# Finer hand-off of the first token transposes to the high-part rounding, with the work split between VectorE and ScalarE, and a reordered ScalarE start-up

A Trainium2 kernel in raw Bass, reviewed for correctness before it was run.

## The reference

~~~python
import numpy as np
import jax
import jax.numpy as jnp
def _softmax(x, axis=-1):
    return jax.nn.softmax(x, axis=axis)
def _gelu(x):
    return jax.nn.gelu(x, approximate=True)
def _silu(x):
    return jax.nn.silu(x)
def _sigmoid(x):
    return jax.nn.sigmoid(x)
def _layernorm(x, axis=-1, eps=1e-05):
    m = jnp.mean(x, axis=axis, keepdims=True)
    v = jnp.var(x, axis=axis, keepdims=True)
    return (x - m) / jnp.sqrt(v + eps)
def _scatter_add(tgt, idx, src, axis=0):
    return tgt.at[idx].add(src)
def _segment_sum(src, seg, n):
    return jax.ops.segment_sum(src, seg, n)
kernel_name = 'mk_cond_resid_d1_seqx_r8_4de8da'
def setup_inputs(seed: int=0):
    np.random.seed(seed)
    _w = jnp.asarray
    def _rec_inputs():
        import jax
        import jax.numpy as jnp
        _rk = jax.random.key(seed)
        x = -0.0005207 + 1.001 * jax.random.normal(jax.random.fold_in(_rk, 1), (8, 128, 128), jnp.float32)
        _lenS = 128 - jax.random.randint(jax.random.fold_in(_rk, 7), (8,), 0, max(1, 128 // 4) + 1, jnp.int32)
        _lenS2 = 128 - jax.random.randint(jax.random.fold_in(_rk, 8), (8,), 0, max(1, 128 // 4) + 1, jnp.int32)
        fside_Bx8_0 = jax.random.uniform(jax.random.fold_in(_rk, 11), (8, 8), jnp.float32, 0.0, 0.556406)
        condB_sharedgateprob = jax.random.uniform(jax.random.fold_in(_rk, 12), (8,), jnp.float32, 0.0, 0.794948)
        return (x, fside_Bx8_0, condB_sharedgateprob)
    x, fside_Bx8_0, condB_sharedgateprob = _rec_inputs()
    def _L0_cond_setup():
        import jax, jax.numpy as jnp
        import numpy as np
        E, B, S, D, F = (8, 2, 128, 128, 512)
        key = jax.random.key(seed)
        ks = jax.random.split(key, 9)
        sc_d = 1.0 / np.sqrt(D)
        sc_f = 1.0 / np.sqrt(F)
        hidden_states = jax.random.normal(ks[0], (B, S, D), dtype=jnp.float32)
        gating_probs = jax.nn.softmax(jax.random.normal(ks[1], (B, E), dtype=jnp.float32), axis=-1)
        shared_gate_prob = jax.nn.sigmoid(jax.random.normal(ks[2], (B, 1), dtype=jnp.float32))
        Wg = jax.random.normal(ks[3], (E, D, F), dtype=jnp.float32) * sc_d
        Wu = jax.random.normal(ks[4], (E, D, F), dtype=jnp.float32) * sc_d
        Wd = jax.random.normal(ks[5], (E, F, D), dtype=jnp.float32) * sc_f
        Sg = jax.random.normal(ks[6], (D, F), dtype=jnp.float32) * sc_d
        Su = jax.random.normal(ks[7], (D, F), dtype=jnp.float32) * sc_d
        Sd = jax.random.normal(ks[8], (F, D), dtype=jnp.float32) * sc_f
        return {'hidden_states': hidden_states, 'gating_probs': gating_probs, 'shared_gate_prob': shared_gate_prob, 'Wg': Wg, 'Wu': Wu, 'Wd': Wd, 'Sg': Sg, 'Su': Su, 'Sd': Sd}
    _L0_cond_all = _L0_cond_setup()
    _L0_cond_in = {k: v for k, v in _L0_cond_all.items() if k in ('Wg', 'Wu', 'Wd', 'Sg', 'Su', 'Sd')}
    del _L0_cond_all
    return {'x': x, 'fside_Bx8_0': fside_Bx8_0, 'condB_sharedgateprob': condB_sharedgateprob, 'L0_cond_Wg': _L0_cond_in['Wg'], 'L0_cond_Wu': _L0_cond_in['Wu'], 'L0_cond_Wd': _L0_cond_in['Wd'], 'L0_cond_Sg': _L0_cond_in['Sg'], 'L0_cond_Su': _L0_cond_in['Su'], 'L0_cond_Sd': _L0_cond_in['Sd']}
def reference(x, fside_Bx8_0, condB_sharedgateprob, L0_cond_Wg, L0_cond_Wu, L0_cond_Wd, L0_cond_Sg, L0_cond_Su, L0_cond_Sd):
    import jax
    import jax.numpy as jnp
    def _L0_cond_ref(hidden_states, gating_probs, shared_gate_prob, Wg, Wu, Wd, Sg, Su, Sd):
        import jax, jax.numpy as jnp
        import numpy as np
        E, B, S, D, F = (8, 2, 128, 128, 512)
        h = hidden_states
        g = jnp.einsum('bsd,edf->ebsf', h, Wg)
        u = jnp.einsum('bsd,edf->ebsf', h, Wu)
        expert_outs = jnp.einsum('ebsf,efd->ebsd', jax.nn.silu(g) * u, Wd)
        expert_output = jnp.einsum('be,ebsd->bsd', gating_probs, expert_outs)
        shared = jnp.einsum('bsf,fd->bsd', jax.nn.silu(h @ Sg) * (h @ Su), Sd)
        sg = shared_gate_prob[:, :, None]
        return (1.0 - sg) * expert_output + sg * shared
    x = x + _L0_cond_ref(x, fside_Bx8_0, condB_sharedgateprob[:, None], L0_cond_Wg, L0_cond_Wu, L0_cond_Wd, L0_cond_Sg, L0_cond_Su, L0_cond_Sd)
    return x
_drawn_inputs = setup_inputs
def setup_inputs(seed=0):
    import zlib
    import numpy as np
    out = dict(_drawn_inputs(seed))
    spreads = {}
    factors = {}
    for name, (base, spread) in spreads.items():
        noise = np.random.default_rng([zlib.crc32(name.encode()), seed]).standard_normal(out[name].shape)
        drawn = base * np.exp(spread * noise) if base else spread * noise
        out[name] = jnp.asarray(drawn.astype(out[name].dtype))
    for name, factor in factors.items():
        out[name] = (out[name] * factor).astype(out[name].dtype)
    return out
~~~

## The kernel before

This version passed the check below.

~~~python
from contextlib import ExitStack
import concourse.bass as bass
from concourse import mybir
FP32 = mybir.dt.float32
FP32R = mybir.dt.float32r
BF16 = mybir.dt.bfloat16
ALU = mybir.AluOpType
ACT = mybir.ActivationFunctionType
P = 128
HALVES = 2
LAG = 2
BANKS = 2
HB = 4
BLK = 32
NAT = [(0, 0), (0, 1), (1, 0), (2, 0)]
GATE, UP, DOWN = range(3)
DMA = 16
WARM_UP = 6
WARM_BETWEEN = 2
def build(nc, x, gates, shared_gate, Wg, Wu, Wd, Sg, Su, Sd, out):
    B, S, D = x.shape
    E, _, F = Wg.shape
    assert S == P and D == P and F % P == 0
    NF = F // P
    UNITS = NF * HALVES
    HBATCH = B // HALVES
    N = HBATCH * S
    NQ = N // P
    PER = P // HBATCH
    HALF_N = N // 2
    HALF_Q = NQ // 2
    MID = (E - 2) // 2
    LAST = (E + 1) * UNITS - 1
    PREPARE = [("slice", 0), ("half", 0)] + [("slice", n) for n in range(1, NF)] + [("half", 1)]
    FIRST_PREPARE = [("slice", 0), ("slice", 1), ("half", 0), ("slice", 2), ("half", 1), ("slice", 3)]
    assert E % 2 == 0 and NF == 4 and UNITS % HB == 0 and UNITS % BANKS == 0 and NQ == 4
    assert LAG == BANKS and HB > LAG and UNITS == LAG + len(PREPARE)
    ctx = ExitStack()
    with ctx:
        def sbuf(name, shape, dtype):
            return ctx.enter_context(nc.sbuf_tensor(name, shape, dtype))
        def sem(name):
            return ctx.enter_context(nc.semaphore(name))
        x_nat = sbuf("x_nat", [P, NQ, D], FP32)
        x_blk = sbuf("x_blk", [P, N], FP32)
        x_t = sbuf("x_t", [P, HALVES, N], FP32)
        x_hi = sbuf("x_hi", [P, HALVES, N], FP32R)
        x_lo = sbuf("x_lo", [P, HALVES, N], FP32R)
        xs = sbuf("xs", [P, HALVES, N], FP32)
        xs_hi = [sbuf(f"xs_hi{i}", [P, HALVES, N], FP32R) for i in range(2)]
        xs_lo = [sbuf(f"xs_lo{i}", [P, HALVES, N], FP32R) for i in range(2)]
        w_raw = [sbuf(f"w_raw{i}", [P, 3, NF, P], FP32) for i in range(2)]
        w_hi = [sbuf(f"w_hi{i}", [P, 3, NF, P], FP32R) for i in range(2)]
        w_lo = [sbuf(f"w_lo{i}", [P, 3, NF, P], FP32R) for i in range(2)]
        silu = [sbuf(f"silu{i}", [P, N], FP32) for i in range(BANKS)]
        h_hi = [sbuf(f"h_hi{i}", [P, N], FP32R) for i in range(HB)]
        h_lo = [sbuf(f"h_lo{i}", [P, N], FP32R) for i in range(HB)]
        h_last = sbuf("h_last", [P, N], FP32)
        gates_sb = sbuf("gates_sb", [P, B, E], FP32)
        not_sg = sbuf("not_sg", [P, B], FP32)
        coef = sbuf("coef", [P, E + 1, B], FP32)
        ident = sbuf("ident", [P, P], FP32)
        table = sbuf("table", [P, 1], FP32)
        base_t = sbuf("base_t", [P, HALVES, N], FP32)
        y_t = sbuf("y_t", [P, HALVES, N], FP32)
        y_blk = sbuf("y_blk", [P, N], FP32)
        out_sb = sbuf("out_sb", [P, NQ, D], FP32)
        def banks(name, n):
            return [ctx.enter_context(nc.psum_tensor(f"{name}{i}", [P, N], FP32)) for i in range(n)]
        y_ps = banks("y_ps", HALVES)
        g_ps = banks("g_ps", BANKS)
        u_ps = banks("u_ps", BANKS)
        h_ps = banks("h_ps", BANKS)
        first_ps = [y_ps[0], h_ps[0]]
        nat_ps = [g_ps[1], u_ps[0], y_ps[0]]
        first_x_loaded = [sem(f"first_x_loaded{i}") for i in range(2)]
        second_x_loaded = sem("second_x_loaded")
        sg_loaded = sem("sg_loaded")
        gates_loaded = sem("gates_loaded")
        first_w_loaded = [[sem(f"first_w_loaded{k}_{i}") for i in range(2)] for k in (GATE, UP)]
        first_down_loaded = sem("first_down_loaded")
        w_loaded = [sem(f"w_loaded{i}") for i in range(2)]
        ident_zeroed = sem("ident_zeroed")
        ident_built = sem("ident_built")
        one_minus = sem("one_minus")
        coef_ready = sem("coef_ready")
        x_transposed = sem("x_transposed")
        x_hi_done = [sem(f"x_hi_done{i}") for i in range(3)]
        first_gate_hi = sem("first_gate_hi")
        x_lo_done = sem("x_lo_done")
        x_t_done = sem("x_t_done")
        x1_turned = sem("x1_turned")
        first_act_hi = sem("first_act_hi")
        first_dve_hi = sem("first_dve_hi")
        first_dve_lo = sem("first_dve_lo")
        first_pool_lo = sem("first_pool_lo")
        base_scaled = sem("base_scaled")
        base_done = sem("base_done")
        xs_done = sem("xs_done")
        xs_hi_done = sem("xs_hi_done")
        xs_lo_done = sem("xs_lo_done")
        w_hi_done = sem("w_hi_done")
        w_lo_done = sem("w_lo_done")
        gate_done = sem("gate_done")
        up_done = sem("up_done")
        silu_done = sem("silu_done")
        hidden_done = sem("hidden_done")
        h_hi_done = sem("h_hi_done")
        h_lo_done = sem("h_lo_done")
        down_done = sem("down_done")
        y0_ready = sem("y0_ready")
        y0_turned = sem("y0_turned")
        y1_ready = sem("y1_ready")
        nat_done = sem("nat_done")
        nat_copied = [sem(f"nat_copied{p}") for p in range(3)]
        blocks_stored = [sem(f"blocks_stored{c}") for c in range(P // BLK)]
        out_stored = [sem(f"out_stored{k}") for k in range(2)]
        x_view = x.rearrange("b s d -> (b s) d").rearrange("(h p q) d -> h p q d", h=HALVES, q=NQ)
        out_view = out.rearrange("b s d -> (b s) d").rearrange("(h p q) d -> h p q d", h=HALVES, q=NQ)
        def in_slices(w):
            return w.rearrange("d (n j) -> d n j", j=P)
        def in_rows(w):
            return w.rearrange("(n p) d -> p n d", p=P)
        def f32(t):
            return t.bitcast(FP32)
        def tokens(t):
            return t.rearrange("p (q b r) -> p q b r", q=NQ, b=HBATCH)
        def by_batch(c):
            return c.unsqueeze(1).unsqueeze(3).to_broadcast([P, NQ, HBATCH, PER])
        def load_slices(queue, k, w, i):
            some = slice(i * NF // 2, (i + 1) * NF // 2)
            queue.dma_start(w_raw[0][:, k, some, :], in_slices(w)[:, some, :]).then_inc(first_w_loaded[k][i], DMA)
        def sync_program(sp):
            def load_tokens(i):
                some = slice(i * HALF_Q, (i + 1) * HALF_Q)
                sp.dma_start(x_nat[:, some, :], x_view[0][:, some, :]).then_inc(first_x_loaded[i], DMA)
            load_tokens(0)
            load_tokens(1)
            load_slices(sp, UP, Su, 0)
            for c in range(P // BLK):
                of = x_view[1][:, :, c * BLK:(c + 1) * BLK].rearrange("(s j) q d -> j q s d", j=BLK)
                sp.dma_start(x_blk[c * BLK:(c + 1) * BLK, :].rearrange("j (q s d) -> j q s d", q=NQ, d=BLK), of)\
                  .then_inc(second_x_loaded, DMA)
            sp.dma_start(w_raw[0][:, DOWN, :, :], in_rows(Sd)).then_inc(first_down_loaded, DMA)
            def load_expert(r, buf):
                sp.dma_start(w_raw[buf][:, GATE, :, :], in_slices(Wg[r])).then_inc(w_loaded[buf], DMA)
                sp.dma_start(w_raw[buf][:, UP, :, :], in_slices(Wu[r])).then_inc(w_loaded[buf], DMA)
                sp.dma_start(w_raw[buf][:, DOWN, :, :], in_rows(Wd[r])).then_inc(w_loaded[buf], DMA)
            load_expert(0, 1)
            sp.dma_start(coef[:, E, :], shared_gate.partition_broadcast(P)).then_inc(sg_loaded, DMA)
            sp.dma_start(gates_sb[:, :, :], gates.partition_broadcast(P)).then_inc(gates_loaded, DMA)
            sp.wait_ge(first_act_hi, 2)
            sp.wait_ge(first_gate_hi, 1)
            sp.wait_ge(first_dve_hi, 2)
            sp.wait_ge(first_dve_lo, 1)
            sp.wait_ge(first_pool_lo, 5)
            load_expert(1, 0)
            with sp.Fori(0, E // 2 - 1) as i:
                sp.wait_ge(w_lo_done, 2 * NF * i + NF)
                load_expert(2 * i + 2, 1)
                sp.wait_ge(w_lo_done, 2 * NF * i + 2 * NF)
                load_expert(2 * i + 3, 0)
            sp.wait_ge(y0_turned, 1)
            for c in range(P // BLK):
                to = out_view[0][:, :, c * BLK:(c + 1) * BLK].rearrange("(s j) q d -> j q s d", j=BLK)
                sp.dma_start(to, y_blk[c * BLK:(c + 1) * BLK, :].rearrange("j (q s d) -> j q s d", q=NQ, d=BLK))\
                  .then_inc(blocks_stored[c], DMA)
            sp.wait_ge(nat_copied[0], 1)
            sp.dma_start(out_view[1][:, 0:HALF_Q, :], out_sb[:, 0:HALF_Q, :]).then_inc(out_stored[0], DMA)
            for c in range(P // BLK):
                sp.wait_ge(blocks_stored[c], DMA)
            sp.wait_ge(out_stored[0], DMA)
            sp.wait_ge(out_stored[1], DMA)
        def gpsimd_program(pool):
            pool.memset(ident[:, :], 0.0).then_inc(ident_zeroed, 1)
            pool.wait_ge(ident_zeroed, 1)
            pool.affine_select(out=ident[:, :], in_=ident[:, :], compare_op=ALU.not_equal, fill=1.0,
                               base=0, pattern=[[-1, P]], channel_multiplier=1).then_inc(ident_built, 1)
            def first_lo(k, n, m):
                pool.tensor_tensor(w_lo[0][:, k, n:m, :], w_raw[0][:, k, n:m, :],
                                   f32(w_hi[0][:, k, n:m, :]), ALU.subtract).then_inc(first_pool_lo, 1)
            pool.wait_ge(first_act_hi, 1)
            first_lo(GATE, 2, 4)
            pool.wait_ge(first_act_hi, 2)
            first_lo(UP, 0, 2)
            pool.wait_ge(first_dve_hi, 1)
            first_lo(UP, 2, 4)
            pool.wait_ge(first_dve_hi, 2)
            first_lo(DOWN, 0, 1)
            first_lo(DOWN, 1, 4)
            def scale(e, h):
                c = coef[:, e - 1, h * HBATCH:(h + 1) * HBATCH]
                pool.tensor_tensor(tokens(xs[:, h, :]), tokens(x_t[:, h, :]), by_batch(c), ALU.mult)\
                    .then_inc(xs_done, 1)
            def slice_lo(n, buf, slices_before):
                pool.wait_ge(w_hi_done, slices_before + n + 1)
                pool.tensor_tensor(w_lo[buf][:, :, n, :], w_raw[buf][:, :, n, :],
                                   f32(w_hi[buf][:, :, n, :]), ALU.subtract).then_inc(w_lo_done, 1)
            def half_lo(h, buf, halves_before):
                pool.wait_ge(xs_hi_done, halves_before + h + 1)
                pool.tensor_tensor(xs_lo[buf][:, h, :], xs[:, h, :], f32(xs_hi[buf][:, h, :]),
                                   ALU.subtract).then_inc(xs_lo_done, 1)
            def prepare(e, buf, halves_before, slices_before):
                for h in range(HALVES):
                    pool.wait_ge(xs_hi_done, halves_before - HALVES + h + 1)
                    pool.wait_ge(xs_lo_done, halves_before - HALVES + h + 1)
                    scale(e, h)
                for kind, n in PREPARE:
                    if kind == "slice":
                        slice_lo(n, buf, slices_before)
                    else:
                        half_lo(n, buf, halves_before)
            slice_lo(0, 1, 0)
            pool.wait_ge(coef_ready, 1)
            pool.wait_ge(x_t_done, 2)
            pool.wait_ge(x1_turned, 1)
            for h in range(HALVES):
                scale(1, h)
            slice_lo(1, 1, 0)
            half_lo(0, 1, 0)
            slice_lo(2, 1, 0)
            half_lo(1, 1, 0)
            slice_lo(3, 1, 0)
            with pool.Fori(0, E // 2 - 1) as i:
                for q in range(2):
                    prepare(2 * i + 2 + q, q, 2 * HALVES * i + HALVES * (q + 1),
                            2 * NF * i + NF * (q + 1))
            prepare(E, 0, HALVES * (E - 1), NF * (E - 1))
            for h in range(HALVES):
                pool.wait_ge(base_scaled, h + 1)
                pool.tensor_tensor(base_t[:, h, :], base_t[:, h, :], x_t[:, h, :], ALU.add)\
                    .then_inc(base_done, 1)
        def scalar_program(act):
            load_slices(act, GATE, Sg, 0)
            load_slices(act, GATE, Sg, 1)
            load_slices(act, UP, Su, 1)
            act.activation(table[:, :], nc.const_aps.tensor(1.0, [P, 1], FP32), ACT.Silu)
            def first_hi(k, n, m):
                act.wait_ge(first_w_loaded[k][n // 2], DMA)
                act.activation(w_hi[0][:, k, n:m, :], w_raw[0][:, k, n:m, :], ACT.Copy)\
                   .then_inc(first_act_hi, 1)
            act.wait_ge(first_w_loaded[GATE][0], DMA)
            act.activation(w_hi[0][:, GATE, 0:2, :], w_raw[0][:, GATE, 0:2, :], ACT.Copy).then_inc(first_gate_hi, 1)
            act.wait_ge(x_transposed, 2)
            act.activation(x_hi[:, 0, HALF_N:N], first_ps[1][:, 0:HALF_N], ACT.Copy).then_inc(x_hi_done[1], 1)
            def first_x_t(i):
                act.wait_ge(x_lo_done, i + 1)
                act.activation(x_t[:, 0, i * HALF_N:(i + 1) * HALF_N], first_ps[i][:, 0:HALF_N], ACT.Copy)\
                   .then_inc(x_t_done, 1)
            first_hi(GATE, 2, 4)
            first_x_t(0)
            first_hi(UP, 0, 2)
            first_x_t(1)
            def second_x_hi():
                act.wait_ge(x1_turned, 1)
                act.activation(x_hi[:, 1, :], x_t[:, 1, :], ACT.Copy).then_inc(x_hi_done[2], 1)
            def xs_hi_half(h, buf, halves_before):
                act.wait_ge(xs_done, halves_before + h + 1)
                act.activation(xs_hi[buf][:, h, :], xs[:, h, :], ACT.Copy).then_inc(xs_hi_done, 1)
            def w_hi_slice(n, buf, loads):
                act.wait_ge(w_loaded[buf], 3 * DMA * loads)
                act.activation(w_hi[buf][:, :, n, :], w_raw[buf][:, :, n, :], ACT.Copy)\
                   .then_inc(w_hi_done, 1)
            def silu_of(n, k):
                act.wait_ge(gate_done, n + 1)
                act.activation(silu[k % BANKS][:, :], g_ps[k % BANKS][:, :], ACT.Silu)\
                   .then_inc(silu_done, 1)
            def hidden_hi(n, k):
                act.wait_ge(hidden_done, n + 1)
                act.activation(h_hi[k % HB][:, :], h_ps[k % BANKS][:, :], ACT.Copy)\
                   .then_inc(h_hi_done, 1)
            def split_next(k, buf, halves_before, loads, order=PREPARE):
                kind, n = order[k - LAG]
                if kind == "slice":
                    w_hi_slice(n, buf, loads)
                else:
                    xs_hi_half(n, buf, halves_before)
            def routed_units(base, nxt):
                for k in range(UNITS):
                    silu_of(base + k, k)
                    if nxt is not None and k == LAG:
                        act.wait_ge(down_done, base)
                    if nxt is not None and k >= LAG:
                        split_next(k, *nxt)
                    if nxt is not None or k < UNITS - 1:
                        hidden_hi(base + k, k)
            for k in range(BANKS):
                silu_of(k, k)
            second_x_hi()
            hidden_hi(0, 0)
            hidden_hi(1, 1)
            for k in range(BANKS, UNITS):
                silu_of(k, k)
                split_next(k, 1, 0, 1, FIRST_PREPARE)
                hidden_hi(k, k)
            with act.Fori(0, E // 2 - 1) as i:
                base = 2 * UNITS * i + UNITS
                routed_units(base, (0, 2 * HALVES * i + HALVES, i + 1))
                routed_units(base + UNITS, (1, 2 * HALVES * i + 2 * HALVES, i + 2))
            routed_units((E - 1) * UNITS, (0, (E - 1) * HALVES, E // 2))
            routed_units(E * UNITS, None)
            act.wait_ge(nat_done, 1)
            act.activation(out_sb[:, 0:HALF_Q, :],
                           nat_ps[0][:, 0:HALF_N].rearrange("p (q d) -> p q d", q=HALF_Q), ACT.Copy)\
               .then_inc(nat_copied[0], 1)
            act.wait_ge(nat_done, 3)
            act.activation(out_sb[:, NQ - 1, :], nat_ps[2][:, 0:D], ACT.Copy).then_inc(nat_copied[2], 1)
            act.wait_ge(nat_copied[1], 1)
            act.wait_ge(nat_copied[2], 1)
            act.dma_start(out_view[1][:, HALF_Q:NQ, :], out_sb[:, HALF_Q:NQ, :]).then_inc(out_stored[1], DMA)
        def vector_program(dve):
            def first_hi(k, n, m):
                dve.tensor_copy(w_hi[0][:, k, n:m, :], w_raw[0][:, k, n:m, :]).then_inc(first_dve_hi, 1)
            dve.wait_ge(x_transposed, 1)
            dve.tensor_copy(x_hi[:, 0, 0:HALF_N], first_ps[0][:, 0:HALF_N]).then_inc(x_hi_done[0], 1)
            dve.wait_ge(first_gate_hi, 1)
            dve.tensor_tensor(w_lo[0][:, GATE, 0:2, :], w_raw[0][:, GATE, 0:2, :],
                              f32(w_hi[0][:, GATE, 0:2, :]), ALU.subtract).then_inc(first_dve_lo, 1)
            for i in range(2):
                cols = slice(i * HALF_N, (i + 1) * HALF_N)
                dve.wait_ge(x_hi_done[i], 1)
                dve.tensor_tensor(x_lo[:, 0, cols], first_ps[i][:, 0:HALF_N], f32(x_hi[:, 0, cols]),
                                  ALU.subtract).then_inc(x_lo_done, 1)
            dve.wait_ge(first_w_loaded[UP][1], DMA)
            first_hi(UP, 2, 4)
            dve.wait_ge(second_x_loaded, DMA * (P // BLK))
            dve.transpose(x_t[:, 1, :], x_blk[:, :]).then_inc(x1_turned, 1)
            def hidden(n, k, first=False, to=None):
                dve.wait_ge(silu_done, n + 1)
                dve.wait_ge(up_done, n + 1)
                if not first:
                    dve.wait_ge(h_lo_done, n - BANKS + 1)
                dve.tensor_tensor((to or h_ps[k % BANKS])[:, :], silu[k % BANKS][:, :], u_ps[k % BANKS][:, :],
                                  ALU.mult).then_inc(hidden_done, 1)
            def hidden_lo(n, k):
                dve.wait_ge(h_hi_done, n + 1)
                dve.tensor_tensor(h_lo[k % HB][:, :], h_ps[k % BANKS][:, :], f32(h_hi[k % HB][:, :]),
                                  ALU.subtract).then_inc(h_lo_done, 1)
            def scale_base(h):
                dve.wait_ge(down_done, NF * (h + 1))
                c = coef[:, E, h * HBATCH:(h + 1) * HBATCH]
                dve.tensor_tensor(tokens(base_t[:, h, :]), tokens(y_ps[h][:, :]), by_batch(c), ALU.mult)\
                   .then_inc(base_scaled, 1)
            def factors():
                dve.wait_ge(sg_loaded, DMA)
                dve.tensor_scalar(not_sg[:, :], coef[:, E, :], -1.0, 1.0, ALU.mult, ALU.add)\
                   .then_inc(one_minus, 1)
                dve.wait_ge(gates_loaded, DMA)
                dve.wait_ge(one_minus, 1)
                dve.tensor_tensor(coef[:, 0:E, :].rearrange("p e b -> p b e"), gates_sb[:, :, :],
                                  not_sg[:, :].unsqueeze(2).to_broadcast([P, B, E]), ALU.mult)\
                   .then_inc(coef_ready, 1)
            dve.wait_ge(x_t_done, 2)
            hidden(0, 0, first=True)
            dve.wait_ge(first_down_loaded, DMA)
            first_hi(DOWN, 0, 4)
            hidden(1, 1, first=True)
            hidden_lo(0, 0)
            hidden_lo(1, 1)
            dve.wait_ge(x_hi_done[2], 1)
            dve.tensor_tensor(x_lo[:, 1, :], x_t[:, 1, :], f32(x_hi[:, 1, :]), ALU.subtract)\
               .then_inc(x_lo_done, 1)
            hidden(2, 2)
            factors()
            hidden_lo(2, 2)
            hidden(3, 3)
            for k in range(4, UNITS):
                hidden(k, k)
                hidden_lo(k - 1, k - 1)
            for k in range(UNITS):
                hidden(UNITS + k, k)
                hidden_lo(UNITS + k - 1, (k - 1) % UNITS)
                if k == 0:
                    scale_base(0)
                if k == 3:
                    scale_base(1)
            with dve.Fori(2, E) as e:
                for k in range(UNITS):
                    hidden(UNITS * e + k, k)
                    hidden_lo(UNITS * e + k - 1, (k - 1) % UNITS)
            for k in range(UNITS - 1):
                hidden(UNITS * E + k, k)
                hidden_lo(UNITS * E + k - 1, (k - 1) % UNITS)
                if k == NF + 1:
                    dve.wait_ge(down_done, LAST + 1 - NF)
                    dve.wait_ge(base_done, 1)
                    dve.tensor_tensor(y_t[:, 0, :], y_ps[0][:, :], base_t[:, 0, :], ALU.add)\
                       .then_inc(y0_ready, 1)
                if k == NF + 2:
                    dve.wait_ge(y0_ready, 1)
                    dve.transpose(y_blk[:, :], y_t[:, 0, :]).then_inc(y0_turned, 1)
            hidden_lo(LAST - 1, UNITS - 2)
            hidden(LAST, UNITS - 1, to=h_last)
            dve.wait_ge(down_done, LAST)
            dve.wait_ge(base_done, 2)
            for i in range(2):
                cols = slice(i * HALF_N, (i + 1) * HALF_N)
                dve.tensor_tensor(y_t[:, 1, cols], y_ps[1][:, cols], base_t[:, 1, cols], ALU.add)\
                   .then_inc(y1_ready, 1)
            dve.wait_ge(nat_done, 2)
            dve.tensor_copy(out_sb[:, HALF_Q, :], nat_ps[1][:, 0:D]).then_inc(nat_copied[1], 1)
        def tensor_program(pe):
            def warm(cols):
                pe.matmul(u_ps[1][:, 0:cols], nc.const_aps.tensor(1.0, [P, P], BF16),
                          nc.const_aps.tensor(1.0, [P, cols], BF16), start=True, stop=True)
            for _ in range(WARM_UP):
                warm(N)
            warm(HALF_N)
            pe.wait_ge(ident_built, 1)
            def down(n, k, buf, begin=False):
                f, h = k % NF, k // NF
                hi, lo = w_hi[buf][:, DOWN, f, :], w_lo[buf][:, DOWN, f, :]
                pe.wait_ge(h_hi_done, n + 1)
                pe.matmul(y_ps[h][:, :], lo, h_hi[k % HB][:, :], start=begin, stop=False,
                          skip_group_check=True)
                pe.matmul(y_ps[h][:, :], hi, h_hi[k % HB][:, :], start=False, stop=False,
                          skip_group_check=True)
                pe.wait_ge(h_lo_done, n + 1)
                pe.matmul(y_ps[h][:, :], hi, h_lo[k % HB][:, :], start=False,
                          stop=f == NF - 1, skip_group_check=True)\
                  .then_inc(down_done, 1)
            for i in range(2):
                pe.wait_ge(first_x_loaded[i], DMA)
                for q in range(HALF_Q):
                    last = pe.transpose(first_ps[i][:, q * P:(q + 1) * P], x_nat[:, i * HALF_Q + q, :],
                                        ident[:, :])
                last.then_inc(x_transposed, 1)
                if i == 0:
                    for _ in range(WARM_BETWEEN):
                        warm(HALF_N)
            pe.wait_ge(first_gate_hi, 1)
            for i in range(2):
                cols = slice(i * HALF_N, (i + 1) * HALF_N)
                pe.wait_ge(x_hi_done[i], 1)
                for f in range(BANKS):
                    pe.matmul(g_ps[f][:, cols], w_hi[0][:, GATE, f, :], x_hi[:, 0, cols], start=i == 0,
                              stop=False, skip_group_check=True)
                pe.wait_ge(first_dve_lo, 1)
                for f in range(BANKS):
                    pe.matmul(g_ps[f][:, cols], w_lo[0][:, GATE, f, :], x_hi[:, 0, cols], start=False,
                              stop=False, skip_group_check=True)
            pe.wait_ge(x_lo_done, 2)
            for f in range(BANKS):
                pe.matmul(g_ps[f][:, :], w_hi[0][:, GATE, f, :], x_lo[:, 0, :], start=False, stop=True,
                          skip_group_check=True).then_inc(gate_done, 1)
            pe.wait_ge(first_act_hi, 2)
            for f in range(BANKS):
                pe.matmul(u_ps[f][:, :], w_hi[0][:, UP, f, :], x_hi[:, 0, :], start=True, stop=False,
                          skip_group_check=True)
            for f in range(BANKS):
                pe.matmul(u_ps[f][:, :], w_hi[0][:, UP, f, :], x_lo[:, 0, :], start=False, stop=False,
                          skip_group_check=True)
            pe.wait_ge(first_pool_lo, 2)
            for f in range(BANKS):
                pe.matmul(u_ps[f][:, :], w_lo[0][:, UP, f, :], x_hi[:, 0, :], start=False, stop=True,
                          skip_group_check=True).then_inc(up_done, 1)
            def first_gate(k):
                f, h = k % NF, k // NF
                g = g_ps[k % BANKS]
                if k == NF:
                    pe.wait_ge(x_hi_done[2], 1)
                    pe.wait_ge(x_lo_done, 3)
                pe.wait_ge(silu_done, k - BANKS + 1)
                pe.wait_ge(first_act_hi, 1)
                pe.matmul(g[:, :], w_hi[0][:, GATE, f, :], x_hi[:, h, :], start=True, stop=False)
                pe.matmul(g[:, :], w_hi[0][:, GATE, f, :], x_lo[:, h, :], start=False, stop=False)
                pe.wait_ge(first_pool_lo, 1)
                pe.matmul(g[:, :], w_lo[0][:, GATE, f, :], x_hi[:, h, :], start=False, stop=True)\
                  .then_inc(gate_done, 1)
            def first_up(k):
                f, h = k % NF, k // NF
                u = u_ps[k % BANKS]
                pe.wait_ge(hidden_done, k - BANKS + 1)
                pe.wait_ge(first_dve_hi, 1)
                pe.matmul(u[:, :], w_hi[0][:, UP, f, :], x_hi[:, h, :], start=True, stop=False)
                pe.matmul(u[:, :], w_hi[0][:, UP, f, :], x_lo[:, h, :], start=False, stop=False)
                pe.wait_ge(first_pool_lo, 3)
                pe.matmul(u[:, :], w_lo[0][:, UP, f, :], x_hi[:, h, :], start=False, stop=True)\
                  .then_inc(up_done, 1)
            first_gate(LAG)
            first_gate(LAG + 1)
            for k in range(LAG, UNITS):
                if k > LAG + 1:
                    first_gate(k)
                first_up(k)
                pe.wait_ge(first_dve_hi, 2)
                pe.wait_ge(first_pool_lo, 4 if k == LAG else 5)
                if k == LAG:
                    pe.wait_ge(x_t_done, 1)
                down(k - LAG, k - LAG, 0, begin=(k - LAG) % NF == 0)
            def routed_expert(base, buf, halves_before, slices_before, first=False):
                for k in range(UNITS):
                    f, h = k % NF, k // NF
                    g, u = g_ps[k % BANKS], u_ps[k % BANKS]
                    if h == 0:
                        pe.wait_ge(w_lo_done, slices_before + f + 1)
                    if f == 0:
                        pe.wait_ge(xs_lo_done, halves_before + h + 1)
                    pe.wait_ge(silu_done, base + k - BANKS + 1)
                    hi, lo = w_hi[buf][:, GATE, f, :], w_lo[buf][:, GATE, f, :]
                    pe.matmul(g[:, :], hi, x_hi[:, h, :], start=True, stop=False)
                    pe.matmul(g[:, :], hi, x_lo[:, h, :], start=False, stop=False)
                    pe.matmul(g[:, :], lo, x_hi[:, h, :], start=False, stop=True).then_inc(gate_done, 1)
                    pe.wait_ge(hidden_done, base + k - BANKS + 1)
                    hi, lo = w_hi[buf][:, UP, f, :], w_lo[buf][:, UP, f, :]
                    pe.matmul(u[:, :], hi, xs_hi[buf][:, h, :], start=True, stop=False)
                    pe.matmul(u[:, :], hi, xs_lo[buf][:, h, :], start=False, stop=False)
                    pe.matmul(u[:, :], lo, xs_hi[buf][:, h, :], start=False, stop=True)\
                      .then_inc(up_done, 1)
                    begin = first and k >= LAG and (k - LAG) % NF == 0
                    if begin:
                        pe.wait_ge(base_scaled, (k - LAG) // NF + 1)
                    down(base + k - LAG, (k - LAG) % UNITS, buf if k >= LAG else 1 - buf, begin=begin)
            routed_expert(UNITS, 1, 0, 0, first=True)
            with pe.Fori(0, MID) as i:
                for q in range(2):
                    routed_expert(2 * UNITS * i + UNITS * (q + 2), q,
                                  2 * HALVES * i + HALVES * (q + 1), 2 * NF * i + NF * (q + 1))
            routed_expert(E * UNITS, 0, HALVES * (E - 1), NF * (E - 1))
            down(LAST - 1, UNITS - 2, 0)
            pe.wait_ge(hidden_done, LAST + 1)
            def natural(q):
                bank, at = NAT[q]
                pe.matmul(nat_ps[bank][:, at * D:(at + 1) * D], h_last[:, q * P:(q + 1) * P],
                          w_raw[0][:, DOWN, NF - 1, :], start=at == 0, stop=False, skip_group_check=True)
            def rest(q):
                bank, at = NAT[q]
                return pe.matmul(nat_ps[bank][:, at * D:(at + 1) * D], y_t[:, 1, q * P:(q + 1) * P], ident[:, :],
                                 start=False, stop=True, is_transpose=True, skip_group_check=True)
            natural(0)
            natural(1)
            natural(2)
            pe.wait_ge(y1_ready, 1)
            rest(0)
            rest(1).then_inc(nat_done, 1)
            pe.wait_ge(y0_ready, 1)
            natural(3)
            pe.wait_ge(y1_ready, 2)
            rest(2).then_inc(nat_done, 1)
            rest(3).then_inc(nat_done, 1)
        sync_program(nc.sync)
        gpsimd_program(nc.gpsimd)
        scalar_program(nc.scalar)
        vector_program(nc.vector)
        tensor_program(nc.tensor)
_INS = ["x", "fside_Bx8_0", "condB_sharedgateprob", "L0_cond_Wg", "L0_cond_Wu", "L0_cond_Wd",
        "L0_cond_Sg", "L0_cond_Su", "L0_cond_Sd"]
def kernel(**inputs):
    import numpy as _np
    import concourse.bacc as _bacc
    from concourse import mybir as _mybir
    from concourse.bass_utils import run_bass_kernel_spmd as _run
    nc = _bacc.Bacc("TRN2", target_bir_lowering=False, num_devices=1)
    arrays, args = {}, []
    for name in _INS:
        a = _np.ascontiguousarray(inputs[name])
        arrays[f"in_{name}"] = a
        args.append(nc.dram_tensor(f"in_{name}", a.shape, _mybir.dt.from_np(a.dtype),
                                   kind="ExternalInput").ap())
    shape = arrays["in_x"].shape
    out = nc.dram_tensor("out", shape, _mybir.dt.float32, kind="ExternalOutput").ap()
    build(nc, *args, out)
    r = _run(nc, [arrays], core_ids=[0])
    return r.results[0]["out"]
~~~

## The change

The change shortens the start of the kernel, where the first half of the tokens is transposed on TensorE and rounded to its FP32R high part. Each of the four transposes now signals `x_transposed`, so VectorE can round the first 128 columns as soon as they exist, while ScalarE rounds the next 128 and later the second half. `x_hi_done[0]` then counts two pieces, and its consumers wait for `X_HI_OPS[0]`. ScalarE fits the rounding of `GATE` slices 2 to 4 into the gap before the last transposes and moves the `UP` rounding ahead of the `x_t` copies; one warm-up matmul is dropped.

~~~diff
--- before.py
+++ after.py
@@ -15,9 +15,10 @@
 NAT = [(0, 0), (0, 1), (1, 0), (2, 0)]
 GATE, UP, DOWN = range(3)
 DMA = 16
 WARM_UP = 6
-WARM_BETWEEN = 2
+WARM_BETWEEN = 1
+X_HI_OPS = [2, 1]
 def build(nc, x, gates, shared_gate, Wg, Wu, Wd, Sg, Su, Sd, out):
     B, S, D = x.shape
     E, _, F = Wg.shape
     assert S == P and D == P and F % P == 0
@@ -240,17 +241,19 @@
                 act.activation(w_hi[0][:, k, n:m, :], w_raw[0][:, k, n:m, :], ACT.Copy)\
                    .then_inc(first_act_hi, 1)
             act.wait_ge(first_w_loaded[GATE][0], DMA)
             act.activation(w_hi[0][:, GATE, 0:2, :], w_raw[0][:, GATE, 0:2, :], ACT.Copy).then_inc(first_gate_hi, 1)
-            act.wait_ge(x_transposed, 2)
+            act.wait_ge(x_transposed, HALF_Q)
+            act.activation(x_hi[:, 0, P:HALF_N], first_ps[0][:, P:HALF_N], ACT.Copy).then_inc(x_hi_done[0], 1)
+            first_hi(GATE, 2, 4)
+            act.wait_ge(x_transposed, NQ)
             act.activation(x_hi[:, 0, HALF_N:N], first_ps[1][:, 0:HALF_N], ACT.Copy).then_inc(x_hi_done[1], 1)
             def first_x_t(i):
                 act.wait_ge(x_lo_done, i + 1)
                 act.activation(x_t[:, 0, i * HALF_N:(i + 1) * HALF_N], first_ps[i][:, 0:HALF_N], ACT.Copy)\
                    .then_inc(x_t_done, 1)
-            first_hi(GATE, 2, 4)
+            first_hi(UP, 0, 2)
             first_x_t(0)
-            first_hi(UP, 0, 2)
             first_x_t(1)
             def second_x_hi():
                 act.wait_ge(x1_turned, 1)
                 act.activation(x_hi[:, 1, :], x_t[:, 1, :], ACT.Copy).then_inc(x_hi_done[2], 1)
@@ -311,15 +314,15 @@
         def vector_program(dve):
             def first_hi(k, n, m):
                 dve.tensor_copy(w_hi[0][:, k, n:m, :], w_raw[0][:, k, n:m, :]).then_inc(first_dve_hi, 1)
             dve.wait_ge(x_transposed, 1)
-            dve.tensor_copy(x_hi[:, 0, 0:HALF_N], first_ps[0][:, 0:HALF_N]).then_inc(x_hi_done[0], 1)
+            dve.tensor_copy(x_hi[:, 0, 0:P], first_ps[0][:, 0:P]).then_inc(x_hi_done[0], 1)
             dve.wait_ge(first_gate_hi, 1)
             dve.tensor_tensor(w_lo[0][:, GATE, 0:2, :], w_raw[0][:, GATE, 0:2, :],
                               f32(w_hi[0][:, GATE, 0:2, :]), ALU.subtract).then_inc(first_dve_lo, 1)
             for i in range(2):
                 cols = slice(i * HALF_N, (i + 1) * HALF_N)
-                dve.wait_ge(x_hi_done[i], 1)
+                dve.wait_ge(x_hi_done[i], X_HI_OPS[i])
                 dve.tensor_tensor(x_lo[:, 0, cols], first_ps[i][:, 0:HALF_N], f32(x_hi[:, 0, cols]),
                                   ALU.subtract).then_inc(x_lo_done, 1)
             dve.wait_ge(first_w_loaded[UP][1], DMA)
             first_hi(UP, 2, 4)
@@ -421,18 +424,17 @@
                   .then_inc(down_done, 1)
             for i in range(2):
                 pe.wait_ge(first_x_loaded[i], DMA)
                 for q in range(HALF_Q):
-                    last = pe.transpose(first_ps[i][:, q * P:(q + 1) * P], x_nat[:, i * HALF_Q + q, :],
-                                        ident[:, :])
-                last.then_inc(x_transposed, 1)
+                    pe.transpose(first_ps[i][:, q * P:(q + 1) * P], x_nat[:, i * HALF_Q + q, :],
+                                 ident[:, :]).then_inc(x_transposed, 1)
                 if i == 0:
                     for _ in range(WARM_BETWEEN):
                         warm(HALF_N)
             pe.wait_ge(first_gate_hi, 1)
             for i in range(2):
                 cols = slice(i * HALF_N, (i + 1) * HALF_N)
-                pe.wait_ge(x_hi_done[i], 1)
+                pe.wait_ge(x_hi_done[i], X_HI_OPS[i])
                 for f in range(BANKS):
                     pe.matmul(g_ps[f][:, cols], w_hi[0][:, GATE, f, :], x_hi[:, 0, cols], start=i == 0,
                               stop=False, skip_group_check=True)
                 pe.wait_ge(first_dve_lo, 1)
~~~

## The check

The check is the build for the chip, then a run in the instruction-level simulator with its race detector on. The run must end, and the outputs must be finite and agree with the reference within bounds. The ways it can end:

A. it passes
B. a data race: two accesses to the same memory (SBUF, PSUM or DRAM) that nothing orders, a PSUM bank conflict among them
C. a semaphore race: a wait that different increments can meet, or an increment or clear that is not ordered with a wait and can change what the wait sees
D. deadlock or hang: instructions wait on each other for ever, whether the build finds the cycle, the simulator stops, or the run times out
E. NaN or inf turns up in an output or on the way
F. wrong values: finite, but they differ from the reference by more than the check allows
G. a read of memory that was never written or still holds another tile's data, or an access out of bounds
H. the build refuses the kernel: no space, an operand or instruction that the hardware rules do not allow, or a check of the builder such as low-precision accumulation
I. the chip stops the program with an error

## The review, before the run

**PSUM bank of `first_ps[0]` (this is `y_ps[0]`), least trusted.** Each PSUM tensor is [128, 512] FP32, which is 2 KiB per partition and exactly one bank. TensorE writes columns 0:128 with the first transpose and 128:256 with the second, and every transpose now carries `.then_inc(x_transposed, 1)`. VectorE still has `dve.wait_ge(x_transposed, 1)`.

Before, the value 1 meant that both transposes into this bank were complete. Now it means only the first is. VectorE then runs `dve.tensor_copy(x_hi[:, 0, 0:P], first_ps[0][:, 0:P])` while TensorE issues the second transpose into `first_ps[0][:, P:2P]` with no wait between. The columns are disjoint, so the bytes are sound, but bank and partitions are the same. The Trainium skill's PSUM page says two engines on one bank and quadrant at once collide even at disjoint columns, and it asks for guarding by bank rather than by address.

No later line orders the pair. The second transpose waits for nothing from VectorE, and VectorE does not wait for 2. With one transpose immediately behind the other, the copy is likely to start while the second is writing.

**A second pair in the same bank.** ScalarE waits `act.wait_ge(x_transposed, HALF_Q)` and reads `first_ps[0][:, P:HALF_N]`. It does not wait for VectorE's copy of 0:P. These are two reads by different engines, which the same page also counts as a collision.

The old code kept clear of both patterns. `first_x_t` waits for `x_lo_done` although it needs no data from it, which keeps ScalarE off a bank VectorE is reading. `NAT` puts output blocks 2 and 3 in separate banks, so TensorE can write one while VectorE copies the other.

**`x_transposed`.** Four increments, all from TensorE in order. Waits are 1 (VectorE), 2 and 4 (ScalarE). Value 4 covers both transposes into `first_ps[1]`, so that bank has no writer while it is read. Safe as counts.

**`x_hi_done[0]`.** One increment from VectorE and one from ScalarE, two in all. TensorE and VectorE wait for `X_HI_OPS[0]` = 2, so both pieces are required and their order does not matter. `x_hi_done[1]` still has one increment and a wait of 1. `x_hi_done[2]` is unchanged. The columns 0:128, 128:256 and 256:512 cover `x_hi[:, 0, :]` exactly.

**`x_lo` for half 0.** VectorE reads all 256 columns of `first_ps[0]` after `x_hi_done[0]` reaches 2. That implies ScalarE saw `x_transposed` at 2 and finished its read. Safe.

**Later reuse of the borrowed banks.** `down` at `k == LAG` waits `x_t_done` 1 before writing `y_ps[0]`. `hidden(0, 0)` is behind `x_t_done` 2 before writing `h_ps[0]`. Both remain sufficient.

**`first_act_hi`.** `GATE` 2:4 is still increment 1 and `UP` 0:2 increment 2, so the waits on GpSimd, TensorE and SP keep their meaning.

**Deadlock.** ScalarE needs transposes 1 to 4 and the weight DMAs before `x_lo_done`. VectorE needs `first_gate_hi` and both `x_hi` pieces, which ScalarE produces before it waits on `x_lo_done`. Moving `first_hi(UP, 0, 2)` before `first_x_t(0)` adds only a DMA wait. There is no cycle.

**Warm-up.** `warm` writes only `u_ps[1]`, which the real group restarts with `start=True`. Dropping one affects time only.

**Numerics, shapes and written bits.** The same rounding is done by a different engine on part of the columns. The low part is computed from the actual `x_hi`, so the split stays consistent. These transposes accumulate onto nothing, and each column read has been written. FP32R outputs and operand shapes are of kinds already in use.

The unresolved place is the bank shared by TensorE's second transpose and VectorE's early copy. A detector that judged only by byte address would let it pass.

A 23%, B 69%, C 2%, D 1%, E 1%, F 1%, G 1%, H 1%, I 1%

Forecast: B

## The result

The version failed with a data race.

~~~text
PsumBankConflict: PSUM bank conflict (core 0): DVE READ(y_ps0) and the earlier PE WRITE(y_ps0) both use PSUM bank 0, partitions 0-31, and nothing orders them: the earlier instruction is PE instruction #9 and engine DVE is only synchronized with PE instructions through #8. Two engines may not access one 2048-byte PSUM bank within the same 32-partition quadrant at the same time, reads included and whether or not their bytes overlap (here partitions 0-127 on PE and 0-127 on DVE): the bank is one single-ported RAM per partition and the hardware does not arbitrate. On trn2 the NEFF runs to completion and NRT reports TRAINIUM_NC_ERROR_TYPE_PSUM_COLLISION (NRT_EXEC_COMPLETED_WITH_ERR, code 1004), a colliding read can return corrupted data and a colliding Activation or DVE write is mostly dropped; measured for every pairing of a PE write, an Activation read or write and a DVE read or write in one block, clean across quadrants and across banks. Order the two with a semaphore wait, or put them on different banks. (neuron-cc's scheduler fences such pairs, in a pass concourse does not run; Tile serializes the accesses to each PSUM bank.)
Prior Instruction I-835 :  PE Matmult out=[dt.float32@y_ps0_set+128:[[512, 128], [1, 128]]] in=[dt.float32@ident_set:[[128, 128], [1, 128]], dt.float32@x_nat_set+128:[[512, 128], [1, 128]]] start_tensor_calc=True stop_tensor_calc=True is_transpose=True tile_size=(128, 128) tile_position=(0, 0)  update:S[x_transposed]++1
Current Instruction I-574 : DVE TensorCopy wait:S[x_transposed]>=1 out=[dt.float32r@x_hi_set:[[1024, 128], [1, 128]]] in=[dt.float32@y_ps0_set:[[512, 128], [1, 128]]]  update:S[x_hi_done0]++1
~~~

## The repair

A later version passed the same check. Against the failing version:

~~~diff
--- before.py
+++ after.py
@@ -17,7 +17,7 @@
 DMA = 16
 WARM_UP = 6
 WARM_BETWEEN = 1
-X_HI_OPS = [2, 1]
+PIECES = [(0, 1), (1, 2), (2, 4)]
 def build(nc, x, gates, shared_gate, Wg, Wu, Wd, Sg, Su, Sd, out):
     B, S, D = x.shape
     E, _, F = Wg.shape
@@ -72,7 +72,7 @@
         g_ps = banks("g_ps", BANKS)
         u_ps = banks("u_ps", BANKS)
         h_ps = banks("h_ps", BANKS)
-        first_ps = [y_ps[0], h_ps[0]]
+        first_ps = [y_ps[0], y_ps[1], h_ps[0]]
         nat_ps = [g_ps[1], u_ps[0], y_ps[0]]
         first_x_loaded = [sem(f"first_x_loaded{i}") for i in range(2)]
         second_x_loaded = sem("second_x_loaded")
@@ -213,7 +213,7 @@
                         half_lo(n, buf, halves_before)
             slice_lo(0, 1, 0)
             pool.wait_ge(coef_ready, 1)
-            pool.wait_ge(x_t_done, 2)
+            pool.wait_ge(x_t_done, len(PIECES))
             pool.wait_ge(x1_turned, 1)
             for h in range(HALVES):
                 scale(1, h)
@@ -242,18 +242,19 @@
                    .then_inc(first_act_hi, 1)
             act.wait_ge(first_w_loaded[GATE][0], DMA)
             act.activation(w_hi[0][:, GATE, 0:2, :], w_raw[0][:, GATE, 0:2, :], ACT.Copy).then_inc(first_gate_hi, 1)
-            act.wait_ge(x_transposed, HALF_Q)
-            act.activation(x_hi[:, 0, P:HALF_N], first_ps[0][:, P:HALF_N], ACT.Copy).then_inc(x_hi_done[0], 1)
+            act.wait_ge(x_transposed, 2)
+            act.activation(x_hi[:, 0, P:HALF_N], first_ps[1][:, 0:P], ACT.Copy).then_inc(x_hi_done[0], 1)
             first_hi(GATE, 2, 4)
-            act.wait_ge(x_transposed, NQ)
-            act.activation(x_hi[:, 0, HALF_N:N], first_ps[1][:, 0:HALF_N], ACT.Copy).then_inc(x_hi_done[1], 1)
+            act.wait_ge(x_transposed, 3)
+            act.activation(x_hi[:, 0, HALF_N:N], first_ps[2][:, 0:HALF_N], ACT.Copy).then_inc(x_hi_done[1], 1)
             def first_x_t(i):
+                n, m = PIECES[i]
                 act.wait_ge(x_lo_done, i + 1)
-                act.activation(x_t[:, 0, i * HALF_N:(i + 1) * HALF_N], first_ps[i][:, 0:HALF_N], ACT.Copy)\
+                act.activation(x_t[:, 0, n * P:m * P], first_ps[i][:, 0:(m - n) * P], ACT.Copy)\
                    .then_inc(x_t_done, 1)
             first_hi(UP, 0, 2)
-            first_x_t(0)
-            first_x_t(1)
+            for i in range(len(PIECES)):
+                first_x_t(i)
             def second_x_hi():
                 act.wait_ge(x1_turned, 1)
                 act.activation(x_hi[:, 1, :], x_t[:, 1, :], ACT.Copy).then_inc(x_hi_done[2], 1)
@@ -319,11 +320,15 @@
             dve.wait_ge(first_gate_hi, 1)
             dve.tensor_tensor(w_lo[0][:, GATE, 0:2, :], w_raw[0][:, GATE, 0:2, :],
                               f32(w_hi[0][:, GATE, 0:2, :]), ALU.subtract).then_inc(first_dve_lo, 1)
-            for i in range(2):
-                cols = slice(i * HALF_N, (i + 1) * HALF_N)
-                dve.wait_ge(x_hi_done[i], X_HI_OPS[i])
-                dve.tensor_tensor(x_lo[:, 0, cols], first_ps[i][:, 0:HALF_N], f32(x_hi[:, 0, cols]),
-                                  ALU.subtract).then_inc(x_lo_done, 1)
+            def first_x_lo(i):
+                n, m = PIECES[i]
+                dve.tensor_tensor(x_lo[:, 0, n * P:m * P], first_ps[i][:, 0:(m - n) * P],
+                                  f32(x_hi[:, 0, n * P:m * P]), ALU.subtract).then_inc(x_lo_done, 1)
+            dve.wait_ge(x_hi_done[0], 2)
+            first_x_lo(0)
+            first_x_lo(1)
+            dve.wait_ge(x_hi_done[1], 1)
+            first_x_lo(2)
             dve.wait_ge(first_w_loaded[UP][1], DMA)
             first_hi(UP, 2, 4)
             dve.wait_ge(second_x_loaded, DMA * (P // BLK))
@@ -353,7 +358,7 @@
                 dve.tensor_tensor(coef[:, 0:E, :].rearrange("p e b -> p b e"), gates_sb[:, :, :],
                                   not_sg[:, :].unsqueeze(2).to_broadcast([P, B, E]), ALU.mult)\
                    .then_inc(coef_ready, 1)
-            dve.wait_ge(x_t_done, 2)
+            dve.wait_ge(x_t_done, len(PIECES))
             hidden(0, 0, first=True)
             dve.wait_ge(first_down_loaded, DMA)
             first_hi(DOWN, 0, 4)
@@ -422,18 +427,22 @@
                 pe.matmul(y_ps[h][:, :], hi, h_lo[k % HB][:, :], start=False,
                           stop=f == NF - 1, skip_group_check=True)\
                   .then_inc(down_done, 1)
-            for i in range(2):
-                pe.wait_ge(first_x_loaded[i], DMA)
-                for q in range(HALF_Q):
-                    pe.transpose(first_ps[i][:, q * P:(q + 1) * P], x_nat[:, i * HALF_Q + q, :],
-                                 ident[:, :]).then_inc(x_transposed, 1)
-                if i == 0:
-                    for _ in range(WARM_BETWEEN):
-                        warm(HALF_N)
+            def transpose_piece(i):
+                n, m = PIECES[i]
+                for q in range(n, m):
+                    last = pe.transpose(first_ps[i][:, (q - n) * P:(q - n + 1) * P], x_nat[:, q, :], ident[:, :])
+                last.then_inc(x_transposed, 1)
+            pe.wait_ge(first_x_loaded[0], DMA)
+            transpose_piece(0)
+            transpose_piece(1)
+            for _ in range(WARM_BETWEEN):
+                warm(HALF_N)
+            pe.wait_ge(first_x_loaded[1], DMA)
+            transpose_piece(2)
             pe.wait_ge(first_gate_hi, 1)
             for i in range(2):
                 cols = slice(i * HALF_N, (i + 1) * HALF_N)
-                pe.wait_ge(x_hi_done[i], X_HI_OPS[i])
+                pe.wait_ge(x_hi_done[i], 2 - i)
                 for f in range(BANKS):
                     pe.matmul(g_ps[f][:, cols], w_hi[0][:, GATE, f, :], x_hi[:, 0, cols], start=i == 0,
                               stop=False, skip_group_check=True)
@@ -441,7 +450,7 @@
                 for f in range(BANKS):
                     pe.matmul(g_ps[f][:, cols], w_lo[0][:, GATE, f, :], x_hi[:, 0, cols], start=False,
                               stop=False, skip_group_check=True)
-            pe.wait_ge(x_lo_done, 2)
+            pe.wait_ge(x_lo_done, len(PIECES))
             for f in range(BANKS):
                 pe.matmul(g_ps[f][:, :], w_hi[0][:, GATE, f, :], x_lo[:, 0, :], start=False, stop=True,
                           skip_group_check=True).then_inc(gate_done, 1)
@@ -461,7 +470,7 @@
                 g = g_ps[k % BANKS]
                 if k == NF:
                     pe.wait_ge(x_hi_done[2], 1)
-                    pe.wait_ge(x_lo_done, 3)
+                    pe.wait_ge(x_lo_done, len(PIECES) + 1)
                 pe.wait_ge(silu_done, k - BANKS + 1)
                 pe.wait_ge(first_act_hi, 1)
                 pe.matmul(g[:, :], w_hi[0][:, GATE, f, :], x_hi[:, h, :], start=True, stop=False)
~~~

## Which parts matter

Each of these was run through the same check:

- the repair without its part at lines 75 to 216 (from `first_ps = [y_ps[0], h_ps[0]]`) of the failing version: was refused by the build ("IndexError: list index out of range /   line 573, in kernel: build(nc, *args, out) /   line 554, in build: scalar_program(nc.scalar)")
- the repair without its part at lines 356 to 356 (from `dve.wait_ge(x_t_done, 2)`) of the failing version: passed the check
- the repair without its part at lines 444 to 464 (from `pe.wait_ge(x_lo_done, 2)`) of the failing version: failed with a data race ("RaceCondition: Single-core race (core 0) / READ(x_lo) without proper synchronization with prior op WRITE(x_lo) which is DVE instruction #5, but this READ is only synchronized with DVE instructions through #4. / Prior Instruction I-583 : DVE TensorTensor wait:S[x_hi_done1]>=1 out=[dt.float32r@x_lo_set+256:[[1024, 128], [1, 256]]] in=[dt.float32@h_ps0_set:[[512, 128], [1, 256]], dt.float32@x_hi_set+256:[[1024, 128], [1, 256]]] op=AluOpType.subtract  update:S[x_lo_done]++1")

## Why

**The fault.** Three lines make it together. The transposes of the first loop trip (`i == 0`) both write `first_ps[0]`, which is `y_ps[0]`. The failing version attached `.then_inc(x_transposed, 1)` to each of them. VectorE kept `dve.wait_ge(x_transposed, 1)` in front of `dve.tensor_copy(x_hi[:, 0, 0:P], first_ps[0][:, 0:P])`.

Before the change only the last transpose of each trip carried the increment, so the value 1 meant that both writes to that bank were over. After it, 1 means only that the first is over.

**How the message arises.** TensorE issues six `warm(N)` and one `warm(HALF_N)`, seven matmuls. The transpose with `q == 0` is the eighth and the one with `q == 1` the ninth. VectorE's wait covers TensorE through #8. The prior instruction is #9, whose output is `y_ps0_set+128`, the second block of 128 columns. VectorE reads columns 0 to 127. The bytes are disjoint, but a [128, 512] FP32 tensor fills one bank, and both instructions use partitions 0-127. TensorE does not wait for VectorE between the two transposes, so neither side orders the pair.

**A second exposed pair.** ScalarE's read of `first_ps[0][:, P:HALF_N]` is unordered with VectorE's copy and lies in the same bank. The tool's message reports one conflict, the other pair, so this one is not shown by a run. By the tool's rule ("reads included"), raising VectorE's wait to 2 would still leave it (not run).

**What removes the fault.** `first_ps = [y_ps[0], y_ps[1], h_ps[0]]` with `PIECES` gives each piece its own bank. VectorE reads `y_ps[0]` while TensorE writes `y_ps[1]`, and ScalarE reads `y_ps[1]` while VectorE reads `y_ps[0]`. `x_transposed` is raised once per piece, when that piece's bank is finished. This is a cure: the accesses no longer share a bank, and the early start of VectorE is kept.

**Lines that follow from it.** The first two pieces now lie in different tensors, so `x_lo` and `x_t` for the first half are made in three operations each.
- The two TensorE waits on `x_lo_done` must rise. Without that part, a wait of 2 covers VectorE only through #4 (copy, `w_lo`, two `x_lo` pieces). The third `x_lo` piece, #5, then races with TensorE's read. The run does not test the later wait, 3 to 4, by itself.
- ScalarE's wait of `NQ` must fall to 3, since only three increments remain (not run alone).
- Without the part at lines 75 to 216 the build fails with an IndexError, because `first_ps[2]` does not exist. That says nothing about the GpSimd wait in the same part.
- Raising VectorE's wait on `x_t_done` from 2 to `len(PIECES)` is not needed for the check, which passed with the wait left at 2. `hidden(0, 0)` also waits for `silu_done`, which ScalarE raises after all the `first_x_t` copies in its program.

**Unrelated.** Writing `2 - i` for `X_HI_OPS[i]` gives the same numbers, 2 and 1. `WARM_BETWEEN = 1` and the earlier `first_hi(UP, 0, 2)` stay in the passing version, so they did no harm.

**Not settled.** No run keeps the failing layout and changes only waits, and the one that keeps `PIECES` without the new bank list does not get past the build.

## On a chip

It can do harm on trn2: the Trainium skill's PSUM page reports that a TensorE write and a VectorE read in one bank and quadrant at the same moment raise `PSUM_COLLISION` (status 1004) and mostly return wrong data to the reader, even at disjoint columns. Nothing shown measures whether these two instructions really overlap in time in this kernel, but no line prevents it.

## The review in hindsight

The review forecast B and named the very pair the tool reported. The deciding step was to ask what the value in an unchanged wait now stands for: "Before, the value 1 meant that both transposes into this bank were complete. Now it means only the first is." It then judged the pair by bank rather than by column, and looked for an ordering in both directions: "The second transpose waits for nothing from VectorE, and VectorE does not wait for 2."

It also found the ScalarE and VectorE reads in the same bank. The tool's message does not name that pair, and the repair separates it as well. The 23% left for a pass rested on a detector that judges by byte address; the message says outright that overlap of bytes does not matter. No real flaw stands out.

## What to carry to other kernels

When an increment moves from the last instruction of a group to every instruction of it, re-read each wait on that semaphore, the unchanged ones included, and state which writes its number now covers. For PSUM, ask this per bank and 32-partition quadrant: two engines on different columns of one bank still need an order, and two reads do too. To start a consumer earlier, put the pieces in separate banks, then recount every semaphore whose number of operations changed.
